# A change to a kernel

A Trainium2 kernel in raw Bass. Each change is traced through the code before it is run; then its result is given, and at the end why.

## The inputs

From the reference program:

~~~python
kernel_name = 'mk_gnn_preln_d4_gnn_r16_04ef42'
~~~

The reference program's inputs, by name, type and shape:

~~~text
x: float32 [3125, 64]
src: int32 [100000]
dst: int32 [100000]
edge_attr_64: float32 [100000, 64]
L0_gnn_Wl: float32 [64, 64]
L0_gnn_Wr: float32 [64, 64]
L0_gnn_att: float32 [1, 4, 16]
L0_gnn_W1: float32 [64, 128]
L0_gnn_b1: float32 [64]
L0_gnn_W2: float32 [64, 64]
L0_gnn_b2: float32 [64]
L1_gnn_W1: float32 [192, 64]
L1_gnn_b1: float32 [64]
L1_gnn_W2: float32 [192, 64]
L1_gnn_b2: float32 [64]
L2_gnn_W: float32 [64, 128]
L2_gnn_b: float32 [64]
L3_gnn_W_att: float32 [64, 512]
L3_gnn_att_src: float32 [8, 64]
L3_gnn_att_dst: float32 [8, 64]
L3_gnn_bias_att: float32 [64]
L3_gnn_W1: float32 [64, 128]
L3_gnn_b1: float32 [128]
L3_gnn_W2: float32 [128, 64]
L3_gnn_b2: float32 [64]
L3_gnn_ln1_g: float32 [64]
L3_gnn_ln1_b: float32 [64]
L3_gnn_ln2_g: float32 [64]
L3_gnn_ln2_b: float32 [64]
~~~

## The kernel

This version passes the check below. Parts that the changes do not touch are left out, as marked.

~~~python
import concourse.bass as bass
from concourse import mybir
from contextlib import ExitStack
import numpy as np
N, D, E = 3125, 64, 100000
P = 128
NC = -(-N // P)
NF = N // P
NR = N - NF * P
NP = NC * P
EP = 125
EC = E // EP
GT = 8
NG = E // (GT * P) + NC
NT = NG * GT
assert NG % 4 == 2 and NG <= P
NG0 = 2 * NG
SG = EC // (2 * GT)
HT = GT // 2
SR = NG // 4
ST = EC // (4 * HT) - SR
MID = (NG - 10) // 4
assert MID >= ST + 2 and (SR + ST) * 4 * HT == EC
REC = D + 2
EPS, SLOPE = 1e-5, 0.2
PM, DENC = 256, 448
# ... lines 27 to 32 stand in the diff
    ctx = ExitStack()
    with ctx:
        def sb(name, shape, dt=F):
            return ctx.enter_context(nc.sbuf_tensor(name, shape, dt))
        def ps(name, shape):
            return ctx.enter_context(nc.psum_tensor(name, shape, F))
        def sem(name):
            return ctx.enter_context(nc.semaphore(name))
        rec = nc.dram_tensor("rec_dram", (P * NT, REC), F).ap()
# ... lines 42 to 48 stand in the diff
        ones = sb("ones", [P, P])
        zrow = sb("zrow", [1, 512])
        onesb = sb("onesb", [P, 1], BF)
        tri = sb("tri", [P, P])
        triinc = sb("triinc", [P, P])
        ident = sb("ident", [P, P])
        identb = sb("identb", [P, P], BF)
# ... lines 56 to 61 stand in the diff
            v = arena[0:EP, k * EC:(k + 1) * EC]
            return v if dt == F else v.bitcast(dt)
        key_i = [cols(0, I), cols(1, I)]
        idf = [cols(2), cols(3)]
        lof = [cols(4), cols(5)]
        bkf = [cols(6), cols(7)]
        slot = [cols(8), cols(9)]
# ... lines 69 to 76 left out
        V3f = V3[:].rearrange("p t h d -> p (t h d)")
        at = [H3 * D]
        def under_V3(parts, *shape):
            size = int(np.prod(shape))
# ... lines 81 to 85 left out
        recst = V3f[0:EP, at[0]:at[0] + 2 * GT * REC].rearrange("p (q t f) -> p q t f", q=2, t=GT)
# ... lines 87 to 95 left out
        vdum = sb("vdum", [1, 4])
        G = sb("G", [P, 4, GT, D + H3])
        oh = sb("oh", [P, 4, GT, P])
        ohb = sb("ohb", [P, 2, GT, P], BF)
        ohT = sb("ohT", [P, 2, GT, P], BF)
# ... lines 101 to 109 left out
        sel3 = sb("sel3", [3 * H3, H3, P], BF)
        mx = sb("mx", [P, 2, H3])
        mn = sb("mn", [P, 2, H3])
        mnr = sb("mnr", [P, H3])
        mnp = sb("mnp", [P, 2, 3 * H3], BF)
        cr = sb("cr", [P, 2, H3])
# ... lines 116 to 121 stand in the diff
        AS = sb("AS", [P, NC, 2 * H3])
        Dn = arena2[:, 0:NC * H3]
        rden, rden0 = (arena2[:, k * NC * H3:(k + 1) * NC * H3].rearrange("p (c h) -> p c h", h=H3) for k in (2, 3))
        b1c0 = sb("b1c0", [D, 1]); b1c3 = sb("b1c3", [2 * D, 1])
# ... lines 126 to 138 left out
        SQ = arena2[:, 3328 + NC * D:3328 + 2 * NC * D].rearrange("p (c d) -> p c d", d=D)
# ... lines 140 to 143 left out
        TB3 = arena[:, 0:NC * (D + H3)].rearrange("p (c d) -> p c d", d=D + H3)
# ... lines 145 to 157 left out
        acc = ps("acc", [P, 4 * 512])
        accw = ps("accw", [P, 512])
        pu = ps("pu", [P, 512])
        pt = ps("pt", [P, 1024])
        ptb = pt[:, 0:512].bitcast(BF)
        psT = pt[:, 512:1024].bitcast(BF)
        names = """iota sel rcp jdone const keys v cnt tot tcol end gm ct ctab rows blank fill attr0 attr1 recst pd scat0 scat1 sst
            sscat0 sscat1 sscat2 sscat3 rob rld0 rld1 rld2 rld3 roh rmm vl slist x wts wtp wtc lnv lns tsrc tp tc lin ev tb up upc xp
# ... lines 166 to 178 stand in the diff
            with eng.Fori(1, n) as i:
                for q in range(2):
                    body(i, q, False)
        class Group:
            def __init__(self, i, t):
                self.g, self.r, self.q, self.turn = i * 4 + t, t % 4, t % 2, i + t // 4
        def after(eng, which, val):
            if not (isinstance(val, int) and val <= 0):
                eng.wait_ge(which, val)
        def quads(eng, n, body, begin=0, end=None):
            if begin == 0:
                for t in range(4):
                    body(Group(0, t))
            turns = n // 4 if end is None else end
            if turns > max(begin, 1):
                with eng.Fori(max(begin, 1), turns) as i:
                    for t in range(4):
                        body(Group(i, t))
            if end is None:
                for t in range(n % 4):
                    body(Group(n // 4, t))
        def pipe(eng, n, step, part=1, between=None, extra=None):
            def at(i, t, all_in=False):
# ... lines 202 to 221 left out
        def _(sp):
            sp.dma_start(key_i[0], t["dst"].rearrange("(p j) -> p j", p=EP)).then_inc(S["keys"], 16)
            sp.dma_start(key_i[1], t["src"].rearrange("(p j) -> p j", p=EP)).then_inc(S["keys"], 16)
# ... lines 225 to 227 left out
            at = 0
            for name, wd in (("L0_gnn_Wl", D), ("L0_gnn_Wr", D), ("L0_gnn_W1", 2 * D), ("L0_gnn_W2", D), ("L2_gnn_W", 2 * D)):
                sp.dma_start(wraw[:, at:at + wd], t[name]).then_inc(S["wts"], 16)
                at += wd
            for k in range(2):
# ... lines 233 to 236 left out
                sp.dma_start(attsd[:, k, :], t["L3_gnn_att_" + ("src", "dst")[k]].rearrange("h c -> (h c)").unsqueeze(0)
                             .to_broadcast([D, H3 * D])).then_inc(S["wts"], 16)
# ... lines 239 to 241 left out
            sp.dma_start(attb[:], t["L0_gnn_att"].rearrange("o h d -> o (h d)").to_broadcast([P, D])).then_inc(S["wts"], 16)
            for k, name in enumerate(("L0_gnn_b2", "L1_gnn_b1", "L1_gnn_b2", "L2_gnn_b", "L3_gnn_b2")):
                sp.dma_start(bias[:, k, :], t[name].unsqueeze(0)).then_inc(S["wts"], 16)
            for k, name in enumerate(("L3_gnn_bias_att", "L3_gnn_ln1_g", "L3_gnn_ln1_b", "L3_gnn_ln2_g", "L3_gnn_ln2_b")):
                sp.dma_start(lnb[:, k, :], t[name].unsqueeze(0).to_broadcast([P, D])).then_inc(S["wts"], 16)
            sp.dma_start(b1c0[:], t["L0_gnn_b1"].unsqueeze(1)).then_inc(S["wts"], 16)
            sp.dma_start(b1c3[:], t["L3_gnn_b1"].unsqueeze(1)).then_inc(S["wts"], 16)
            sp.wait_ge(S["blank"], 4)
            for k in range(2):
# ... lines 251 to 261 stand in the diff
                after(sp, S["rmm"], a.g - 3)
                sp.dma_start(G[:, a.r, :, 0:REC], recv[:, bass.ds(a.g * GT, GT), :]).then_inc(S[f"rld{a.r}"], 16)
            quads(sp, NG, recs)
            def table(k, n, src):
                sp.wait_ge(S["tsrc"], n)
                sp.dma_start(tab[k].rearrange("(c p) d -> p c d", p=P), src).then_inc(S["tb"], 16)
            def stage_gathers(x, n, R0, mid=None):
                def body(a):
                    after(sp, S[f"{x}g{a.r}"], (R0[a.r] + a.turn) * 16 * GT)
                    sp.dma_start(jst[:, a.r, :], jidx[:, bass.ds(a.g * GT, GT)]).then_inc(S[f"{x}j{a.r}"], 16)
                if mid is None:
                    quads(sp, n, body)
                    return
                quads(sp, n, body, 0, mid)
                for r in range(4):
                    sp.wait_ge(S[f"sscat{r}"], (SR + ST) * 16 * HT)
                sp.dma_start(slraw[:], slv).then_inc(S["slist"], 16)
                quads(sp, n, body, mid, mid + 2)
                sp.wait_ge(S["jdone"], 2)
                quads(sp, n, body, mid + 2)
# ... lines 282 to 291 stand in the diff
            sp.dma_start(out[NF * P:N, :], OUTN[0:NR, NF, :]).then_inc(S["out"], 16)
            sp.wait_ge(S["out"], 32)
# ... lines 294 to 299 stand in the diff
            gp.memset(X[:], 0.0).then_inc(S["x"], 1)
            gp.memset(blank[:], 0.0).then_inc(S["blank"], 1)
            gp.memset(slraw[:], 0.0).then_inc(S["blank"], 1)
            gp.wait_ge(S["blank"], 2)
            gp.memset(blank[:, :, D + 1:REC], -1.0).then_inc(S["blank"], 1)
            gp.memset(slraw[:, :, 1:2], -1.0).then_inc(S["blank"], 1)
            gp.wait_ge(S["const"], 2)
            gp.affine_select(out=tri[:], in_=ones[:], compare_op=ALU.is_gt, fill=0.0, base=0,
                             pattern=[[1, P]], channel_multiplier=-1).then_inc(S["const"], 1)
            gp.affine_select(out=triinc[:], in_=ones[:], compare_op=ALU.is_ge, fill=0.0, base=0,
                             pattern=[[1, P]], channel_multiplier=-1).then_inc(S["const"], 1)
            gp.affine_select(out=ident[:], in_=ones[:], compare_op=ALU.is_equal, fill=0.0, base=0,
                             pattern=[[1, P]], channel_multiplier=-1).then_inc(S["const"], 1)
            for n, (sel, H) in enumerate(((sel0, H0), (sel3, H3))):
                gp.memset(sel[:], 0.0).then_inc(S["sel"], 1)
                for k in range(3):
                    gp.wait_ge(S["sel"], 4 * n + k + 1)
                    gp.affine_select(out=sel[:], in_=sel[:], compare_op=ALU.not_equal, fill=1.0, base=-k * H,
                                     pattern=[[-1, H], [0, P]], channel_multiplier=1).then_inc(S["sel"], 1)
            gp.wait_ge(S["fill"], 16 * 3)
            def hold(sem_, val, count):
                gp.wait_ge(S["pd"], count)
                gp.wait_ge(sem_, val)
                nc.gpsimd.tensor_tensor(pdum[:, 1:2], pdum[:, 0:1], pdum[:, 0:1], ALU.add).then_inc(S["pd"], 1)
            def scatter_recs(i, q, first):
                hold(S[f"attr{q}"], (i + 1) * 16, i * 4 + 2 * q + 1)
                hold(S["recst"], (2 * i + q + 1) * 3, i * 4 + 2 * q + 2)
                for k in range(GT):
                    gp.indirect_dma_start(rec[:, :], bass.IndirectOffsetOnAxis(ap=rowst[:, q, k:k + 1], axis=0),
                                          recst[:, q, k, :], None).then_inc(S[f"scat{q}"], 16)
# ... lines 330 to 337 left out
            def gather(x, n, R0, k, wd, freed, scatters=0):
                gp.wait_ge(S["tb"], 16 * (k + 1))
                def rows(a, base, per):
                    at = base + a.g * per
                    hold(S[f"{x}j{a.r}"], (R0[a.r] + a.turn + 1) * 16, at)
                    which, val = freed(a)
                    if isinstance(val, int) and val <= 0:
                        which, val = S[f"{x}j{a.r}"], 16
                    hold(which, val, at + 1)
                    for j in range(GT):
                        gp.indirect_dma_start(G[:, a.r, j, 0:wd], None, tab[k][:, :],
                                              bass.IndirectOffsetOnAxis(ap=jst[:, a.r, j:j + 1], axis=0)).then_inc(S[f"{x}g{a.r}"], 16)
                def rows_and_scatter(a):
                    rows(a, held[0], 3)
                    scatter_s(a.g + 4 * SR, a.r, held[0] + a.g * 3 + 2)
                if scatters:
                    quads(gp, n, rows_and_scatter, 0, scatters)
                    held[0] += 4 * scatters
# ... lines 356 to 364 stand in the diff
            act.wait_ge(S["wtp"], 1)
            A.copy(WT[0:D, :, :], pt[0:D, 0:5 * D].rearrange("p (k d) -> p k d", d=D)).then_inc(S["wtc"], 1)
            for k in (2, 4):
                A.copy(WT[D:2 * D, k, :], pt[D:2 * D, k * D:(k + 1) * D]).then_inc(S["wtc"], 1)
            ntc, nln = [0], [0]
            def transposed(K, dst=None):
                for b in range(-(-NC // 4)):
# ... lines 372 to 374 left out
                    A.copy((T if dst is None else dst)[0:K, b * 512:b * 512 + m], pt[0:K, bank:bank + m]).then_inc(S["tc"], 1)
# ... lines 376 to 380 left out
            def ff_up(n0, func, K, b1):
                for g in range(8):
                    act.wait_ge(S["up"], n0 + g + 1)
                    A.activation(T2[0:K, g * 400:(g + 1) * 400], (pu, accw)[g % 2][0:K, 0:400], func, bias=b1[:]).then_inc(S["upc"], 1)
            sqrt_()
            transposed(D)
            act.wait_ge(S["rows"], 2)
            def stage(i, q, first):
# ... lines 389 to 394 stand in the diff
            pairs(act, SG, stage)
            for q in range(2):
                act.wait_ge(S[f"scat{q}"], SG * 16 * GT)
            def stage_s(s, r, turn):
                c = bass.ds(s * HT, HT)
                after(act, S[f"sscat{r}"], turn * 16 * HT)
                nc.scalar.copy(sst[:, r, :, 0:1], idf[0][:, c].unsqueeze(2)).then_inc(S["sst"], 1)
                nc.scalar.copy(sst[:, r, :, 1:2], lof[1][:, c].unsqueeze(2)).then_inc(S["sst"], 1)
                nc.scalar.copy(rowst[:, r, 0:HT], rowidx[1][:, c]).then_inc(S["sst"], 1)
            def rec_oh(a):
                act.wait_ge(S["roh"], a.g + 1)
                after(act, S["rmm"], a.g - 1)
                nc.scalar.copy(ohb[:, a.q], oh[:, a.r]).then_inc(S["rob"], 1)
# ... lines 408 to 414 left out
            def attention(x, n, H):
# ... lines 416 to 419 left out
                def step(z, a, b, c):
# ... lines 421 to 425 left out
                    if a:
                        act.wait_ge(S[x + "tr"], a.g + 1)
                        after(act, S[x + "pm"], a.g - 1)
                        src = ptb.rearrange("p (t n) -> p t n", n=P)
                        A.copy(ohT[:, a.q], src).then_inc(S[x + "oht"], 1)
                        after(act, S[x + "mx"], (a.g - 1) * H)
                        A.activation(pen[:, a.q], src, ACT.Copy, bias=-BIG, scale=BIG).then_inc(S[x + "pen"], 1)
# ... lines 433 to 437 left out
                    if a:
                        after(act, S[x + "ag"], a.g - 3)
                        A.copy(oh[:, a.r], ohb[:, a.q]).then_inc(S[x + "ohf"], 1)
# ... lines 441 to 482 left out
        def _(v):
            V = nc.vector
            n = [0]
            def link(ins):
                n[0] += 1
                ins.then_inc(S["v"], 1)
                v.wait_ge(S["v"], n[0])
# ... lines 490 to 496 left out
            v.wait_ge(S["keys"], 32)
# ... lines 498 to 504 left out
            base = n[0]
            with v.Fori(0, NC) as b:
                bs = iota[0:EP, bass.ds(b, 1)]
                for l in range(2):
                    V.tensor_scalar(mask[l], bkf[l], bs, 0.0, ALU.is_equal, ALU.add,
                                    accum_out=cnt[l][:, bass.ds(b, 1)]).then_inc(S["cnt"], 1)
# ... lines 511 to 523 left out
            for l in range(2):
                V.tensor_scalar(gmat[:, l, :], iota[0:NC, 0:NG], endc[:, l:l + 1], None, ALU.is_ge).then_inc(S["gm"], 1)
            v.wait_ge(S["ct"], 1)
            V.tensor_scalar(ctab[:, :], acc[0:1, 0:2 * NG], float(NC - 1), None, ALU.min).then_inc(S["ctab"], 1)
            with v.Fori(0, NC) as b:
                bs = iota[0:EP, bass.ds(b, 1)]
                for l in range(2):
                    V.tensor_scalar(mask[l], bkf[l], bs, None, ALU.is_equal).then_inc(S["vl"], 1)
                v.wait_ge(S["vl"], b * 7 + 2)
                for l in range(2):
                    V.tensor_tensor_scan(pos[l], sone, mask[l], off[l][:, bass.ds(b, 1)], ALU.mult, ALU.add).then_inc(S["vl"], 1)
                v.wait_ge(S["vl"], b * 7 + 4)
                V.memset(vdum[:, 0:1], 0.0).then_inc(S["vl"], 1)
                for l in range(2):
                    V.copy_predicated(slot[l], mask[l].bitcast(U), pos[l]).then_inc(S["vl"], 1)
                v.wait_ge(S["vl"], b * 7 + 7)
            for l in range(2):
                link(V.tensor_scalar(key_i[0], slot[l], -1.0, None, ALU.add))
                link(V.tensor_scalar(key_i[1], key_i[0], 7, None, ALU.logical_shift_right))
                link(V.tensor_scalar(key_i[0], key_i[0], 127, None, ALU.bitwise_and))
                link(V.tensor_copy(pos[0], key_i[0]))
# ... lines 545 to 550 stand in the diff
                link(V.tensor_scalar(st[:, 0, :], st[:, 0, :], 1.0 / D, None, ALU.mult))
                link(V.tensor_tensor(XC, src, st[:, 0, :].unsqueeze(2).to_broadcast([P, NC, D]), ALU.subtract))
                link(V.tensor_tensor(SQ, XC, XC, ALU.mult))
                link(V.tensor_reduce(st[:, 1, :], SQ, AX, ALU.add))
                V.tensor_scalar(st[:, 1, :], st[:, 1, :], 1.0 / D, EPS, ALU.mult, ALU.add).then_inc(S["lnv"], 1)
# ... lines 556 to 564 left out
            acc_n = acc[:, 0:NC * D].rearrange("p (c d) -> p c d", d=D)
# ... lines 566 to 578 left out
            V.memset(vdum[:, 0:1], 0.0).then_inc(S["ev"], 1)
            v.wait_ge(S["lin"], 1)
            link(V.tensor_copy(GL, acc_n))
            parts_of(GL, H0, D)
            link(V.memset(A0[:], 0.0))
# ... lines 584 to 589 stand in the diff
                V.tensor_copy(jidx[:, c].unsqueeze(2), G[:, a.r, :, D:D + 1]).then_inc(S["rcp"], 1)
                V.tensor_copy(iloc[:, c].unsqueeze(2), G[:, a.r, :, D + 1:REC]).then_inc(S["rcp"], 1)
                after(v, S["rmm"], a.g - 3)
                V.tensor_tensor(oh[:, a.r], iota1.unsqueeze(1).to_broadcast([P, GT, P]),
                                G[:, a.r, :, D + 1:REC].to_broadcast([P, GT, P]), ALU.is_equal).then_inc(S["roh"], 1)
            quads(v, NG, rec_tiles)
            v.wait_ge(S["rmm"], NG)
# ... lines 597 to 602 left out
            V.tensor_tensor(nbr_r[:], nbr_r[:], deg_b, ALU.mult).then_inc(S["ev"], 1)
            V.memset(vdum[:, 0:1], 0.0).then_inc(S["jdone"], 1)
            def second_list():
# ... lines 606 to 608 left out
                V.memset(vdum[:, 3:4], 0.0).then_inc(S["jdone"], 1)
            def chunk_of(g):
                return nc.values_load(ctab[0:1, bass.ds(g, 1)], engines=[mybir.EngineType.DVE], min_val=0, max_val=NC - 1,
                                      skip_runtime_bounds_check_because="the table is capped at the last chunk")
            def onehots(o, which, a):
                V.tensor_tensor(o, iotab[:].unsqueeze(1).to_broadcast([P, GT, P]),
                                iloc[:, bass.ds(a.g * GT, GT)].unsqueeze(2).to_broadcast([P, GT, P]),
                                ALU.is_equal).then_inc(which, 1)
            def attention(x, n, H):
# ... lines 618 to 621 left out
                def new_maximum(b):
# ... lines 623 to 628 left out
                    V.tensor_tensor(cr[:, b.q, 0:H], m, mn[:, b.q, 0:H], ALU.subtract).then_inc(S[x + "mn"], 1)
# ... lines 630 to 635 left out
                    V.tensor_tensor(mnr[:, 0:H], mn[:, b.q, 0:H], mp[0], ALU.subtract).then_inc(S[x + "mp"], 1)
                    V.tensor_tensor(mp[1], mn[:, b.q, 0:H], mp[0], ALU.subtract).then_inc(S[x + "mp"], 1)
                    v.wait_ge(S[x + "mp"], 4 * b.g + 3)
                    V.tensor_tensor(mp[2], mnr[:, 0:H], mp[1], ALU.subtract).then_inc(S[x + "mp"], 1)
                def step(z, a, b, c):
# ... lines 641 to 648 left out
                    def add_up():
# ... lines 650 to 652 left out
                        at = 2 * c.g
# ... lines 654 to 693 left out
                    if a:
# ... lines 695 to 719 left out
                        V.tensor_copy(p3[0], s3).then_inc(S[x + "sp"], 1)
                        v.wait_ge(S[x + "sp"], 4 * a.g + 1)
                        V.tensor_tensor(r3, s3, p3[0], ALU.subtract).then_inc(S[x + "sp"], 1)
                        V.tensor_tensor(p3[1], s3, p3[0], ALU.subtract).then_inc(S[x + "sp"], 1)
                        v.wait_ge(S[x + "sp"], 4 * a.g + 3)
                        V.tensor_tensor(p3[2], r3, p3[1], ALU.subtract).then_inc(S[x + "sp"], 1)
# ... lines 726 to 732 left out
                    if b:
# ... lines 734 to 738 left out
                        V.tensor_reduce(mne[:, 0:wd].rearrange("p (t h) -> p t h", h=H), pm, AX, ALU.add).then_inc(S[x + "d"], 1)
                        v.wait_ge(S[x + "d"], 3 * b.g + 1)
                        V.tensor_tensor(w_b, sc[:, b.q, 0:wd], mne[:, 0:wd], ALU.subtract).then_inc(S[x + "d"], 1)
# ... lines 742 to 761 left out
            for c in range(NC):
                last = V.tensor_tensor(CAT[:, c, 0:D].rearrange("p (h d) -> p h d", h=H0), A0v[:, c, :, 0:D // H0],
                                       rden0[:, c, 0:H0].unsqueeze(2).to_broadcast([P, H0, D // H0]), ALU.mult)
            last.then_inc(S["v"], 1)
            n[0] += 1
# ... lines 767 to 780 stand in the diff
                    link(V.tensor_tensor(CAT[:, :, D:2 * D], CAT[:, :, D:2 * D], Hn[:], ALU.subtract))
# ... lines 782 to 788 stand in the diff
                else:
                    link(V.tensor_tensor(XC, acc_n, hasin[:].unsqueeze(2).to_broadcast([P, NC, D]), ALU.mult))
# ... lines 791 to 797 stand in the diff
            link(V.tensor_copy(TB3[:, :, 0:D], Hn[:]))
            V.tensor_copy(TB3[:, :, D:D + H3], AS[:, :, 0:H3]).then_inc(S["tsrc"], 1)
            Mv = M[:].rearrange("p (c h) -> p c h", h=H3)
            parts_of(AS[:, :, H3:2 * H3], H3, H3)
# ... lines 802 to 808 stand in the diff
            v.wait_ge(S["init3"], 1)
            attention("d", NG, H3)
            Dv = Dn[:].rearrange("p (c h) -> p c h", h=H3)
            link(V.tensor_scalar(rden[:], Dv, 1e-16, None, ALU.add))
            link(V.reciprocal(rden[:], rden[:]))
            link(V.tensor_scalar(rden[:], rden[:], 1.0 / H3, None, ALU.mult))
            for c in range(NC):
                o = acc3[:, c * H3 * D:(c + 1) * H3 * D].rearrange("p (h d) -> p h d", d=D)
                V.tensor_tensor(o, o, rden[:, c, :].unsqueeze(2).to_broadcast([P, H3, D]), ALU.mult).then_inc(S["fac"], 1)
            v.wait_ge(S["fmm"], NC)
# ... lines 819 to 821 left out
            V.memset(vdum[:, 0:1], 0.0).then_inc(S["ev"], 1)
# ... lines 823 to 825 left out
            V.tensor_tensor(OUTN, X[:], Hn[:], ALU.add).then_inc(S["xp"], 1)
        @block.tensor
        def _(pe):
# ... lines 829 to 835 left out
            for l in range(2):
                o = pu[0:EP, 64 + 32 * l:64 + 32 * l + NC]
                nc.tensor.matmul(o, tri[0:EP, 0:EP], cnt[l][:], start=True, stop=False)
                last = nc.tensor.matmul(o, t128[:, l, :], tri[0:NC, 0:NC], start=False, stop=True)
            last.then_inc(S["end"], 1)
# ... lines 841 to 846 stand in the diff
                last = nc.tensor.transpose(pt[0:wd, k * D:(k + 1) * D], wraw[:, at:at + wd], ident[0:D, 0:D])
                at += wd
            last.then_inc(S["wtp"], 1)
# ... lines 850 to 877 left out
            def zero_acc():
                for k in range(4):
                    nc.tensor.matmul(acc[:, k * 512:(k + 1) * 512], zrow[0:1, 0:P], zrow[0:1, :], start=True, stop=True,
                                     skip_group_check=True)
# ... lines 882 to 886 left out
            transposes(Hn[:], D)
            product([(T, D, WT[0:D, 0, :])], D)
            pe.wait_ge(S["ev"], 2)
            product([(T, D, WT[0:D, 1, :])], D)
            pe.wait_ge(S["tsrc"], 1)
# ... lines 892 to 897 stand in the diff
                pe.wait_ge(S["rob"], a.g + 1)
                pe.wait_ge(S["roh"], a.g + 1)
                o, od = acc[:, bass.ds(chunk * D, D)], accw[:, bass.ds(chunk, 1)]
                for k in range(GT):
                    nc.tensor.matmul(o, oh[:, a.r, k, :], G[:, a.r, k, 0:D], start=False, stop=True, skip_group_check=True)
# ... lines 903 to 905 left out
            def attention(x, n, H, width):
# ... lines 907 to 909 left out
                def step(z, a, b, c):
# ... lines 911 to 916 left out
                    def own_rows():
                        at = chunk_of(a.g) * (3 * width)
# ... lines 919 to 932 left out
                    def gathered(k):
                        if H == H0:
                            left = V0[:, c.q, k].rearrange("p h e -> p (h e)")
                        else:
                            left = V3[:, k].rearrange("p h d -> p (h d)")
                            if k < GT - VA:
                                pe.wait_ge(S[x + "v"], (GT - VA) * c.g + k + 1)
                            else:
                                pe.wait_ge(S[x + "va"], VA * c.g + k - (GT - VA) + 1)
                        m = nc.tensor.matmul(accw[:, 0:H * HD], oh[:, c.r, k, :], left, start=k == 0, stop=k == GT - 1)
                        if k == GT - 1:
                            m.then_inc(S[x + "ag"], 1)
# ... lines 945 to 1000 left out
            hidden(WT[:, 2, :], 2 * D, 0)
            product([(T2, D, WT[0:D, 3, :])], D, 0)
            for r in range(3):
# ... lines 1004 to 1017 stand in the diff
                    transposes(nbr_r[:], D)
                if r < 2:
                    product([(T, 2 * D, W1a[:, r, :]), (NRT, D, W1b[:, r, :])], D, 1 + r)
# ... lines 1021 to 1025 left out
            pe.wait_ge(S["tsrc"], 5)
            pe.wait_ge(S["init3"], 1)
            attention("d", NG, H3, H3)
            for c in range(NC + 1):
                if c < NC:
                    pe.wait_ge(S["fac"], c + 1)
                    if c >= 2:
                        pe.wait_ge(S["ftc"], c - 1)
# ... lines 1034 to 1036 left out
                    last.then_inc(S["ftp"], 1)
                if c:
                    pe.wait_ge(S["ftc"], c)
# ... lines 1040 to 1042 left out
                    last.then_inc(S["fmm"], 1)
# ... lines 1044 to 1066 left out
~~~

## The check

Each version is built for the chip and then run in the instruction-level simulator with its race detector on. The run must end, and the outputs must be finite and agree with the reference within bounds. A version can fail by a data race, a semaphore race, a deadlock, NaN or inf, wrong values, a read of memory that it has not written, or a refusal by the build. The simulator fills memory that was never written with NaN and refuses most reads of bytes that still belong to an earlier tile.

## Change 1, to the kernel above

~~~diff
--- before.py
+++ after.py
@@ -27,6 +27,17 @@
 VA = 5
 BIG = 1e30
 H0, H3 = 4, 8
+LG = 11
+SW = 1 << LG
+KEYOFF = 13 << 20
+KEYINF = (NC << 20) + P
+BT = 16
+NB = 93
+MT = NB * BT
+CJ = NC + 3
+NFIL = NC * CJ
+KP = 80
+assert E // P + NC * NC + 3 * NC <= MT
 def build(nc, t, out):
     F, I, U, BF = mybir.dt.float32, mybir.dt.int32, mybir.dt.uint32, mybir.dt.bfloat16
     ALU, ACT, AX = mybir.AluOpType, mybir.ActivationFunctionType, mybir.AxisListType.X
@@ -42,7 +53,8 @@
         recv = rec.rearrange("(p t) f -> p t f", p=P)
         slist = nc.dram_tensor("slist_dram", (P * NT, 2), F).ap()
         slv = slist.rearrange("(p t) f -> p t f", p=P)
-        tab = [nc.dram_tensor(f"tab{k}_dram", (NP, w), F).ap() for k, w in enumerate((D, D, D, D, D + H3))]
+        tab = [nc.dram_tensor(f"tab{k}_dram", (NP, w), F).ap() for k, w in ((0, D), (1, D + H3))]
+        mt = nc.dram_tensor("mt_dram", (NB, P, BT * P), BF).ap()
         iota = sb("iota", [P, P])
         iota1 = iota[:, :]
         iotab = sb("iotab", [P, P], BF)
@@ -56,6 +68,11 @@
         jidx = sb("jidx", [P, 2 * NT], U)
         iloc = sb("iloc", [P, 2 * NT], BF)
         ctab = sb("ctab", [1, 2 * NG], I)
+        jtab = sb("jtab", [1, MT], I)
+        pidx_i = sb("pidx_i", [P, 8], I)
+        kcol = sb("kcol", [P, 1])
+        sgn = sb("sgn", [P, 8])
+        pads = sb("pads", [NC, 128])
         arena = sb("arena", [P, 13312])
         arena2 = sb("arena2", [P, 6628])
         def cols(k, dt=F):
@@ -116,6 +133,21 @@
         w = sb("w", [P, 2, GT * H3])
         V0 = sb("V0", [P, 2, GT, H0, D // H0 + 1])
         junk = sb("junk", [P, 2, GT * P], BF)
+        ohf_ = oh[:].rearrange("p r t n -> p (r t n)")
+        SB_ = [G[:].rearrange("p r t f -> p (r t f)")[:, 0:SW], ohf_[:, 0:SW]]
+        bkoh = ohf_.bitcast(BF)[0:EP, :].rearrange("p (q f) -> p q f", q=2)[:, :, 0:2 * KP * NC].rearrange("p q (l c b) -> p q l c b", l=2, b=NC)
+        KI = ohf_[:, 0:MT].bitcast(I)
+        KI2 = ohf_[:, SW:SW + MT].bitcast(I)
+        SL = G[:].rearrange("p r t f -> p (r t f)").bitcast(BF)[:, 0:MT]
+        DL = G[:].rearrange("p r t f -> p (r t f)").bitcast(BF)[:, MT:2 * MT]
+        mst = ohf_.bitcast(BF)[:, 2 * SW:4 * SW].rearrange("p (q f) -> p q f", q=2)
+        Dg = junk[0:NC].rearrange("p q f -> p (q f)").bitcast(F)[:, 0:NFIL]
+        kfm_i = arena2[:, 2200:2200 + NFIL].bitcast(I)
+        itab = arena2[0:1, 2112:2112 + MT // 4].bitcast(I)
+        kfm = arena2[:, 2200:2200 + NFIL]
+        mring = ohf_.bitcast(BF).rearrange("p (r t n) -> p r t n", r=4, n=P)
+        hsp = V3f.bitcast(BF)[:, 0:NC * 3 * D]
+        hspv = hsp.rearrange("p (c k d) -> p c k d", k=3, d=D)
         X = sb("X", [P, NC, D])
         Hn = sb("Hn", [P, NC, D])
         M = sb("M", [P, NC * H3])
@@ -166,13 +198,14 @@
             aoh aohf atr aoht apen aown au asp ast asc abc amx amn amp acr apm ad aw av aag aA
             doh dohf dtr doht dpen down du dsp dst dsc dbc dmx dmn dmp dcr dpm dd dw dv dva dag dA
             dden ddn coh cmm init3
-            fac ftp ftc fmm out""".split()
-        names += [f"{x}{k}{r}" for x in "acd" for k in "jg" for r in range(4)]
+            fac ftp ftc fmm out
+            bk bkm pdg pbc srt stp moh mmm mev mo0 mo1 ml0 ml1 ml2 ml3 pix""".split()
+        names += [f"{x}{k}{r}" for x in "ad" for k in "jg" for r in range(4)]
         S = {x: sem("s_" + x) for x in names}
         attr_v = t["edge_attr_64"].rearrange("(p j) d -> p j d", p=EP)
         block = ctx.enter_context(nc.Block())
         def turns_before(r):
-            return [r * len(range(k, NG, 4)) for k in range(4)]
+            return [r * len(range(k, NB, 4)) for k in range(4)]
         def pairs(eng, n, body):
             for q in range(2):
                 body(0, q, True)
@@ -251,11 +284,10 @@
                 sp.dma_start(recv[:, k * NT // 2:(k + 1) * NT // 2, :].rearrange("p (a b) f -> p a (b f)", b=GT),
                              blank[:].rearrange("p b f -> p (b f)").unsqueeze(1).to_broadcast([P, NG // 2, GT * REC])).then_inc(S["fill"], 16)
             sp.dma_start(slv, slraw[:]).then_inc(S["fill"], 16)
-            def attrs(i, q, first):
-                if not first:
-                    sp.wait_ge(S[f"scat{q}"], i * 16 * GT)
-                sp.dma_start(recst[:, q, :, 0:D], attr_v[:, bass.ds((i * 2 + q) * GT, GT), :]).then_inc(S[f"attr{q}"], 16)
-            pairs(sp, SG, attrs)
+            def matrices_out(a):
+                sp.wait_ge(S["mev"], 2 * a.g + 2)
+                sp.dma_start(mt[bass.ds(a.g, 1)].rearrange("o p f -> p (o f)"), mst[:, a.q, :]).then_inc(S[f"mo{a.q}"], 16)
+            quads(sp, NB, matrices_out)
             for q in range(2):
                 sp.wait_ge(S[f"scat{q}"], SG * 16 * GT)
             def recs(a):
@@ -282,10 +314,14 @@
             table(0, 1, GR)
             sp.wait_ge(S["jdone"], 1)
             stage_gathers("a", NG0, (0,) * 4, MID)
+            sp.wait_ge(S["aag"], NG0)
             for r in range(3):
-                table(1 + r, 2 + r, Hn[:])
-                stage_gathers("c", NG, turns_before(r))
-            table(4, 5, TB3)
+                def matrices_in(a):
+                    after(sp, S["cmm"], r * NB + a.g - 3)
+                    sp.dma_start(mring[:, a.r].rearrange("p t n -> p (t n)"), mt[bass.ds(a.g, 1)].rearrange("o p f -> p (o f)")
+                                 ).then_inc(S[f"ml{a.r}"], 16)
+                quads(sp, NB, matrices_in)
+            table(1, 5, TB3)
             stage_gathers("d", NG, (0,) * 4)
             sp.wait_ge(S["xp"], 1)
             sp.dma_start(out[0:NF * P, :].rearrange("(c p) d -> p c d", p=P), OUTN[:, 0:NF, :]).then_inc(S["out"], 16)
@@ -294,6 +330,8 @@
         @block.gpsimd
         def _(gp):
             gp.iota(iota_i[:], [[1, P]], base=0, channel_multiplier=0).then_inc(S["iota"], 1)
+            gp.iota(pidx_i[:, 7:8], [[0, 1]], base=0, channel_multiplier=1).then_inc(S["pix"], 1)
+            gp.iota(kfm_i, [[32, NC], [1, CJ]], base=0, channel_multiplier=0).then_inc(S["pix"], 1)
             gp.memset(ones[:], 1.0).then_inc(S["const"], 1)
             gp.memset(zrow[:], 0.0).then_inc(S["const"], 1)
             gp.memset(pdum[:], 0.0).then_inc(S["pd"], 1)
@@ -356,9 +394,7 @@
                 quads(gp, n, lambda a: rows(a, held[0], 2), scatters)
                 held[0] += 2 * n
             gather("a", NG0, (0,) * 4, 0, D, lambda a: (S["av"], a.g - 3), ST)
-            for r in range(3):
-                gather("c", NG, turns_before(r), 1 + r, D, lambda a: (S["cmm"], r * NG + a.g - 3))
-            gather("d", NG, (0,) * 4, 4, D + H3, lambda a: (S["dag"], a.g - 3))
+            gather("d", NG, (0,) * 4, 1, D + H3, lambda a: (S["dag"], a.g - 3))
         @block.scalar
         def _(act):
             A = nc.scalar
@@ -389,6 +425,7 @@
                 c = bass.ds((i * 2 + q) * GT, GT)
                 if not first:
                     act.wait_ge(S[f"scat{q}"], i * 16 * GT)
+                nc.scalar.dma_start(recst[:, q, :, 0:D], attr_v[:, c, :]).then_inc(S[f"attr{q}"], 16)
                 nc.scalar.copy(recst[:, q, :, D:D + 1], idf[1][:, c].unsqueeze(2)).then_inc(S["recst"], 1)
                 nc.scalar.copy(recst[:, q, :, D + 1:D + 2], lof[0][:, c].unsqueeze(2)).then_inc(S["recst"], 1)
                 nc.scalar.copy(rowst[:, q, :], rowidx[0][:, c]).then_inc(S["recst"], 1)
@@ -545,6 +582,46 @@
                 link(V.tensor_copy(pos[1], key_i[1]))
                 link(V.scalar_tensor_tensor(slot[l], pos[0], float(NT), pos[1], ALU.mult, ALU.add))
                 V.tensor_copy(rowidx[l][:], slot[l]).then_inc(S["rows"], 1)
+            def bucket_ones(i, q, first):
+                c = bass.ds((i * 2 + q) * KP, KP)
+                if not first:
+                    v.wait_ge(S["bkm"], i * 2 + q - 1)
+                for l in range(2):
+                    V.tensor_tensor(bkoh[:, q, l], iota[0:EP, 0:NC].unsqueeze(1).to_broadcast([EP, KP, NC]),
+                                    bkf[l][:, c].unsqueeze(2).to_broadcast([EP, KP, NC]), ALU.is_equal).then_inc(S["bk"], 1)
+            pairs(v, EC // (2 * KP), bucket_ones)
+            link(V.memset(SB_[0], float(KEYINF - KEYOFF)))
+            keys = SB_[0][0:EP, 0:EC]
+            link(V.scalar_tensor_tensor(keys, bkf[0], 32.0, bkf[1], ALU.mult, ALU.add))
+            link(V.scalar_tensor_tensor(keys, keys, 128.0, lof[0], ALU.mult, ALU.add))
+            link(V.tensor_scalar(keys, keys, 256.0, float(-KEYOFF), ALU.mult, ALU.add))
+            link(V.tensor_tensor(keys, keys, lof[1], ALU.add))
+            v.wait_ge(S["pix"], 2)
+            link(V.tensor_copy(kcol[:], pidx_i[:, 7:8]))
+            for q in range(7):
+                link(V.tensor_scalar(pidx_i[:, q:q + 1], pidx_i[:, 7:8], q, 1, ALU.logical_shift_right, ALU.bitwise_and))
+            link(V.tensor_copy(sgn[:, 0:7], pidx_i[:, 0:7]))
+            link(V.tensor_scalar(sgn[:, 0:7], sgn[:, 0:7], -2.0, 1.0, ALU.mult, ALU.add))
+            link(V.tensor_scalar(kfm, kfm_i, float(1 << 15), float(-(NC << 20)), ALU.mult, ALU.add))
+            v.wait_ge(S["bkm"], EC // KP)
+            count = pu[0:NC, 160:160 + NC]
+            tiles, ti, need = pads[:, 0:NC], pads[:, 32:32 + NC], pads[:, 64:64 + CJ]
+            row, row_i = pads[:, 96:100], pads[:, 100:104].bitcast(I)
+            link(V.tensor_scalar(ti, count, float(P - 1), None, ALU.add))
+            link(V.tensor_copy(tiles.bitcast(I), ti))
+            link(V.tensor_scalar(tiles.bitcast(I), tiles.bitcast(I), 7, None, ALU.logical_shift_right))
+            link(V.tensor_copy(ti, tiles.bitcast(I)))
+            link(V.scalar_tensor_tensor(need[:, 0:NC], ti, float(P), count, ALU.mult, ALU.subtract))
+            link(V.tensor_reduce(row[:, 0:1], ti, AX, ALU.add))
+            link(V.tensor_scalar(row[:, 1:2], row[:, 0:1], 3.0, None, ALU.add))
+            link(V.tensor_copy(row_i[:, 0:1], row[:, 1:2]))
+            link(V.tensor_scalar(row_i[:, 0:1], row_i[:, 0:1], 2, None, ALU.logical_shift_right))
+            link(V.tensor_copy(row[:, 1:2], row_i[:, 0:1]))
+            link(V.scalar_tensor_tensor(row[:, 2:3], row[:, 1:2], 4.0, row[:, 0:1], ALU.mult, ALU.subtract))
+            for m in range(3):
+                link(V.tensor_scalar(need[:, NC + m:NC + m + 1], row[:, 2:3], float(m), float(P), ALU.is_gt, ALU.mult))
+            V.tensor_tensor(Dg.rearrange("p (i j) -> p i j", j=CJ), ident[0:NC, 0:NC].unsqueeze(2).to_broadcast([NC, NC, CJ]),
+                            need.unsqueeze(1).to_broadcast([NC, NC, CJ]), ALU.mult).then_inc(S["pdg"], 1)
             nln = [0]
             def norm(dst, src, g=None, b=None):
                 link(V.tensor_reduce(st[:, 0, :], src, AX, ALU.add))
@@ -584,6 +661,92 @@
             V.memset(vdum[:, 0:1], 0.0).then_inc(S["ev"], 1)
             v.wait_ge(S["lin"], 2)
             V.tensor_copy(GR, acc_n).then_inc(S["tsrc"], 1)
+            v.wait_ge(S["pbc"], 1)
+            for h in range(2):
+                fill = SB_[0][:, EC + h * NFIL // 2:EC + (h + 1) * NFIL // 2]
+                link(V.scalar_tensor_tensor(fill, pt[:, h * 512:h * 512 + NFIL // 2], kcol[:, 0:1], kfm[:, h * NFIL // 2:(h + 1) * NFIL // 2],
+                                            ALU.is_gt, ALU.mult))
+                link(V.tensor_scalar(fill, fill, float(KEYINF - KEYOFF), None, ALU.add))
+            at, turned = [0], [0]
+            def compare(dist, size):
+                src, dst = SB_[at[0]], SB_[1 - at[0]]
+                def halves(buf, lo, step):
+                    if size is None:
+                        return buf.rearrange("p (g k d) -> p g k d", k=2, d=dist)[:, :, lo, :]
+                    both = buf.rearrange("p (o r g k d) -> p o r g k d", r=2, g=size // (2 * dist), k=2, d=dist)
+                    return [both[:, :, r, :, lo if r == 0 or not step else 1 - lo, :] for r in range(2)]
+                if size is None:
+                    V.tensor_tensor(halves(dst, 0, 0), halves(src, 0, 0), halves(src, 1, 0), ALU.min).then_inc(S["v"], 1)
+                    V.tensor_tensor(halves(dst, 1, 0), halves(src, 0, 0), halves(src, 1, 0), ALU.max).then_inc(S["v"], 1)
+                    n[0] += 2
+                else:
+                    for op, k in ((ALU.min, 0), (ALU.max, 1)):
+                        o, a, b = halves(dst, k, 1), halves(src, 0, 0), halves(src, 1, 0)
+                        for r in range(2):
+                            V.tensor_tensor(o[r], a[r], b[r], op).then_inc(S["v"], 1)
+                            n[0] += 1
+                at[0] = 1 - at[0]
+                v.wait_ge(S["v"], n[0])
+            def signed(k):
+                buf = SB_[at[0]]
+                link(V.tensor_scalar(buf, buf, sgn[:, k - LG:k - LG + 1], None, ALU.mult))
+            def turn_over(k=None):
+                V.memset(vdum[:, 0:1], 0.0).then_inc(S["srt"], 1)
+                dst = SB_[1 - at[0]]
+                for q in range(4):
+                    v.wait_ge(S["stp"], 4 * turned[0] + q + 1)
+                    o, i = dst[:, q * 512:(q + 1) * 512], acc[:, q * 512:(q + 1) * 512]
+                    if k is None:
+                        V.tensor_copy(o, i).then_inc(S["v"], 1)
+                    else:
+                        V.tensor_scalar(o, i, sgn[:, k - LG:k - LG + 1], None, ALU.mult).then_inc(S["v"], 1)
+                    n[0] += 1
+                v.wait_ge(S["v"], n[0])
+                turned[0] += 1
+                at[0] = 1 - at[0]
+            for k in range(1, LG + 8):
+                if k == LG:
+                    signed(k)
+                if k > LG:
+                    turn_over()
+                    for q in reversed(range(k - LG)):
+                        compare(1 << q, 1 << (k - LG) if k < LG + 7 else None)
+                    turn_over(k if k < LG + 7 else None)
+                for q in reversed(range(min(k, LG))):
+                    compare(1 << q, 1 << k if k < LG else None)
+                if LG <= k < LG + 7:
+                    signed(k)
+            V.memset(vdum[:, 0:1], 0.0).then_inc(S["srt"], 1)
+            v.wait_ge(S["stp"], 4 * turned[0] + 4)
+            link(V.tensor_scalar(KI.rearrange("p (g b) -> p b g", b=BT), acc[:, :].rearrange("p (b g) -> p b g", g=P)[:, :, 0:NB],
+                                 float(KEYOFF), None, ALU.add))
+            link(V.tensor_scalar(KI2, KI, 255, None, ALU.bitwise_and))
+            link(V.tensor_copy(SL, KI2))
+            link(V.tensor_scalar(KI2, KI, 8, 127, ALU.logical_shift_right, ALU.bitwise_and))
+            link(V.tensor_copy(DL, KI2))
+            link(V.tensor_scalar(jtab[:], KI[0:1, :], 15, 31, ALU.logical_shift_right, ALU.bitwise_and))
+            link(V.tensor_scalar(jtab[:], jtab[:], NC - 1, None, ALU.min))
+            link(V.tensor_scalar(itab, KI[0:1, :].rearrange("o (g k) -> o g k", k=4)[:, :, 0], 20, None, ALU.logical_shift_right))
+            link(V.tensor_scalar(itab, itab, NC - 1, None, ALU.min))
+            def matrix_ones(u, q):
+                after(v, S["mmm"], u - 1)
+                for o, lo in ((ohT, SL), (ohb, DL)):
+                    V.tensor_tensor(o[:, q], iotab[:].unsqueeze(1).to_broadcast([P, GT, P]),
+                                    lo[:, bass.ds(u * GT, GT)].unsqueeze(2).to_broadcast([P, GT, P]), ALU.is_equal).then_inc(S["moh"], 1)
+            def matrix_kept(u, q, slot, uses):
+                v.wait_ge(S["mmm"], u + 1)
+                after(v, S[f"mo{slot}"], uses * 16)
+                V.tensor_copy(mst[:, slot, q * GT * P:(q + 1) * GT * P], acc[:, q * GT * P:(q + 1) * GT * P]).then_inc(S["mev"], 1)
+            def matrices(a):
+                matrix_ones(a.g * 2, 0)
+                if not (isinstance(a.g, int) and a.g == 0):
+                    matrix_kept(a.g * 2 - 1, 1, 1 - a.q, (a.turn - a.r // 4) * 2 + a.r // 2 - 1 if a.q else a.turn * 2 + a.r // 2 - 1)
+                matrix_ones(a.g * 2 + 1, 1)
+                matrix_kept(a.g * 2, 0, a.q, a.turn * 2 + a.r // 2)
+            quads(v, NB, matrices)
+            matrix_kept(2 * NB - 1, 1, (NB - 1) % 2, (NB - 1) // 2)
+            for q in range(2):
+                v.wait_ge(S[f"mo{q}"], 16 * len(range(q, NB, 2)))
             def rec_tiles(a):
                 v.wait_ge(S[f"rld{a.r}"], (a.turn + 1) * 16)
                 c = bass.ds(a.g * GT, GT)
@@ -767,14 +930,15 @@
             V.tensor_copy(CAT[:, :, D:2 * D], Hn[:]).then_inc(S["ev"], 1)
             v.wait_ge(S["lin"], 3)
             link(V.tensor_tensor(X[:], X[:], acc_n, ALU.add))
+            def split_rows():
+                link(V.tensor_copy(hspv[:, :, 0, :], Hn[:]))
+                link(V.tensor_tensor(SQ, Hn[:], hspv[:, :, 0, :], ALU.subtract))
+                link(V.tensor_copy(hspv[:, :, 1, :], SQ))
+                V.tensor_tensor(hspv[:, :, 2, :], SQ, hspv[:, :, 1, :], ALU.subtract).then_inc(S["tsrc"], 1)
             norm(Hn[:], X[:])
-            V.memset(vdum[:, 0:1], 0.0).then_inc(S["tsrc"], 1)
+            split_rows()
             for r in range(3):
-                def gathered(a):
-                    after(v, S["cmm"], r * NG + a.g - 3)
-                    onehots(oh[:, a.r], S["coh"], a)
-                quads(v, NG, gathered)
-                v.wait_ge(S["cmm"], (r + 1) * NG)
+                v.wait_ge(S["cmm"], (r + 1) * NB)
                 link(V.tensor_copy(CAT[:, :, 0:D], Hn[:]))
                 link(V.tensor_tensor(CAT[:, :, D:2 * D], acc_n, deg_b, ALU.mult))
                 if r == 2:
@@ -782,7 +946,8 @@
                 V.memset(vdum[:, 0:1], 0.0).then_inc(S["ev"], 1)
                 v.wait_ge(S["lin"], 4 + r)
                 if r == 0:
-                    V.tensor_scalar(Hn[:], acc_n, 0.0, None, ALU.max).then_inc(S["tsrc"], 1)
+                    link(V.tensor_scalar(Hn[:], acc_n, 0.0, None, ALU.max))
+                    split_rows()
                     continue
                 if r == 1:
                     link(V.tensor_scalar(XC, acc_n, 0.0, None, ALU.max))
@@ -791,7 +956,7 @@
                 link(V.tensor_tensor(X[:], X[:], XC, ALU.add))
                 norm(Hn[:], X[:])
                 if r == 1:
-                    V.memset(vdum[:, 0:1], 0.0).then_inc(S["tsrc"], 1)
+                    split_rows()
             V.memset(vdum[:, 0:1], 0.0).then_inc(S["ev"], 1)
             v.wait_ge(S["lin"], 7)
             link(V.tensor_copy(AS[:], acc[:, 0:NC * 2 * H3].rearrange("p (c h) -> p c h", h=2 * H3)))
@@ -802,7 +967,7 @@
             link(V.tensor_tensor(Mv, AS[:, :, 0:H3], AS[:, :, H3:2 * H3], ALU.add))
             link(V.scalar_tensor_tensor(Mv, Mv, SLOPE, Mv, ALU.mult, ALU.max))
             link(V.memset(Dn[:], 1.0))
-            v.wait_ge(S["tb"], 16 * 5)
+            v.wait_ge(S["tb"], 16 * 2)
             for h in range(H3):
                 last = V.tensor_copy(acc3.rearrange("p (c h d) -> p c h d", h=H3, d=D)[:, :, h, :], Hn[:])
             last.then_inc(S["init3"], 1)
@@ -841,6 +1006,13 @@
             pe.wait_ge(S["gm"], 2)
             last = nc.tensor.matmul(acc[0:1, 0:2 * NG], ones[0:NC, 0:1], gmat[:, :, :].rearrange("p l t -> p (l t)"), start=True, stop=True)
             last.then_inc(S["ct"], 1)
+            def bucket_count(i, q, first):
+                pe.wait_ge(S["bk"], 4 * i + 2 * q + 2)
+                for k in range(KP):
+                    last = nc.tensor.matmul(pu[0:NC, 160:160 + NC], bkoh[:, q, 0, k, :], bkoh[:, q, 1, k, :],
+                                            start=first and q == 0 and k == 0, stop=True, skip_group_check=True)
+                last.then_inc(S["bkm"], 1)
+            pairs(pe, EC // (2 * KP), bucket_count)
             pe.wait_ge(S["wts"], 16 * 31)
             at = 0
             for k, wd in enumerate((D, D, 2 * D, D, 2 * D)):
@@ -892,6 +1064,33 @@
             def chunk_of(g):
                 return nc.values_load(ctab[0:1, bass.ds(g, 1)], engines=[mybir.EngineType.PE], min_val=0, max_val=NC - 1,
                                       skip_runtime_bounds_check_because="the table is capped at the last chunk")
+            pe.wait_ge(S["pdg"], 1)
+            for h in range(2):
+                last = nc.tensor.matmul(pt[:, h * 512:h * 512 + NFIL // 2], ones[0:NC, :], Dg[:, h * NFIL // 2:(h + 1) * NFIL // 2],
+                                        start=True, stop=True)
+            last.then_inc(S["pbc"], 1)
+            at = 0
+            for k in range(15):
+                pe.wait_ge(S["srt"], k + 1)
+                if k % 2 == 0:
+                    at = (at + (LG * (LG + 1) // 2 if k == 0 else 1 + LG)) % 2
+                else:
+                    at = (at + 1 + (k + 1) // 2) % 2
+                for b in range(16):
+                    last = nc.tensor.transpose(acc[:, b * P:(b + 1) * P], SB_[at][:, b * P:(b + 1) * P], ident[:])
+                    if b % 4 == 3:
+                        last.then_inc(S["stp"], 1)
+            def matrix_mm(a):
+                for q in range(2):
+                    u = a.g * 2 + q
+                    pe.wait_ge(S["moh"], u * 2 + 2)
+                    after(pe, S["mev"], u - 1)
+                    for k in range(GT):
+                        last = nc.tensor.matmul(acc[:, (q * GT + k) * P:(q * GT + k + 1) * P], ohT[:, q, k, :], ohb[:, q, k, :],
+                                                start=True, stop=True)
+                    last.then_inc(S["mmm"], 1)
+            quads(pe, NB, matrix_mm)
+            pe.wait_ge(S["mev"], 2 * NB)
             zero_acc()
             def rec_mm(a):
                 chunk = chunk_of(a.g)
@@ -1004,14 +1203,19 @@
                 pe.wait_ge(S["tsrc"], 2 + r)
                 zero_acc()
                 def mean_mm(a):
-                    chunk = chunk_of(a.g)
-                    pe.wait_ge(S["coh"], r * NG + a.g + 1)
-                    pe.wait_ge(S[f"cg{a.r}"], (turns_before(r)[a.r] + a.turn + 1) * 16 * GT)
-                    o = acc[:, bass.ds(chunk * D, D)]
-                    for k in range(GT):
-                        last = nc.tensor.matmul(o, oh[:, a.r, k, :], G[:, a.r, k, 0:D], start=False, stop=True, skip_group_check=True)
+                    pe.wait_ge(S[f"ml{a.r}"], (turns_before(r)[a.r] + a.turn + 1) * 16)
+                    for g in range(BT // 4):
+                        chunk = nc.values_load(itab[0:1, bass.ds(a.g * (BT // 4) + g, 1)], engines=[mybir.EngineType.PE], min_val=0, max_val=NC - 1,
+                                               skip_runtime_bounds_check_because="the table is capped at the last chunk")
+                        o = acc[:, bass.ds(chunk * D, D)]
+                        for k in range(4):
+                            rows = nc.values_load(jtab[0:1, bass.ds(a.g * BT + g * 4 + k, 1)], engines=[mybir.EngineType.PE], min_val=0,
+                                                  max_val=NC - 1, skip_runtime_bounds_check_because="the table is capped at the last chunk")
+                            for m in range(3):
+                                last = nc.tensor.matmul(o, mring[:, a.r, g * 4 + k, :], hsp[:, bass.ds(rows * (3 * D) + m * D, D)],
+                                                        start=False, stop=True, skip_group_check=True)
                     last.then_inc(S["cmm"], 1)
-                quads(pe, NG, mean_mm)
+                quads(pe, NB, mean_mm)
                 pe.wait_ge(S["ev"], 5 + r)
                 transposes(CAT, 2 * D)
                 if r == 0:
~~~

### Trace

1. Hunks in order.
   - Constants LG=11, SW=2048, BT=16, NB=93, MT=1488, KP=80.
   - DRAM `tab` shrinks to two tensors; `mt` is added.
   - SBUF gains `jtab`, `pidx_i`, `kcol`, `sgn`, `pads`. Views `SB_`, `bkoh`, `KI`, `SL`, `mst`, `mring`, `hsp`, `kfm`, `itab` are laid over `G`, `oh`, `V3`, `junk`, `arena2`.
   - Semaphores `bk`…`ml3`, `pix` are added; the `c` gather set goes; `turns_before` uses NB.
   - SP: `attrs` is replaced by `matrices_out`; three `table`/`stage_gathers` rounds become `matrices_in`.
   - Pool: two iotas added, three gathers removed. ACT issues the attribute DMA.
   - Vector: bucket counts, sort, matrices, `split_rows`. PE: `bucket_count`, pad broadcast, sort transposes, `matrix_mm`, new `mean_mm`.

2. Sizes. NC=25, CJ=28, NFIL=700, EC=800. The assert gives 781+625+75=1481 <= 1488. `G` has 4*8*72=2304 floats, so `SB_[0]` (2048) fits. `oh` has 4096 floats; `SB_[1]`, `mst` (floats 2048 to 4095) and `mring` (8192 bf16) fit. `hsp` takes 4800 bf16, or 2400 floats. The new named tensors add about 6.5 KB per partition; the total cannot be formed from the printed lines. The placement of `XC` and others in `arena2` beside `kfm` (2200) and `itab` (2112) is left out.

3. Bucket counts. `v.wait_ge(S["bkm"], i * 2 + q - 1)`: at i=1, q=0 it needs 1, the reader of slot 0 in turn 0. At i=4, q=1 it needs 8, the reader of group 7. PE waits `4 * i + 2 * q + 2`, both halves of the group. Five turns cover 800 columns, and `start` is true once only. `v.wait_ge(S["bkm"], EC // KP)` waits for 10 before `count` is read. The handoff holds.

4. Are the keys exact? The term before the offset is at most (24*32+24)*128+127=101503, times 256, less 13<<20. That result is a multiple of 256. Adding `lof[1]` stays below 2^24. KEYINF-KEYOFF is (12<<20)+128, also below. A fill key is i<<20 + j<<15 + 128, so its source low part is 128 and matches no column of `iotab`: a zero row. `need` rounds each bucket to 128 and each row of tiles to a multiple of four. Values are sound.

5. Sort buffers. Vector does 55 compares for k=1..10 and 11 for k=11, total 66; PE has `LG * (LG + 1) // 2`=66, so `at`=0. For k=12, one turn plus one compare; PE index 1 adds 1+1. Index 2 adds 1+11. Seven levels with two turns make 14 indices, and the final read makes 15, as `range(15)`. `stp` waits run 4*turned+q+1, bank by bank; PE cannot rewrite `acc` before the next `srt`. The direction bits agree: k=12 flips on partition bit 1, as `sgn[:, 1]`; k=17 uses size 64, and 2*64=128.

6. Matrix building. PE before unit u waits `mev` >= u-1, so unit u-2 was evacuated from the same half of `acc`. Vector waits `mmm` >= u-1 before refilling the one-hots. For odd g, the `uses` argument of the second half of group g-1 is one too small. Is `mst` then overwritten early? The first half of that same group already waited `a.turn * 2 + a.r // 2` on the same slot, so nothing is lost. The tail uses slot 0 with 46, correct. Vector then waits for all `mo` counts (47 and 46 stores) before `rec_tiles`, so `mt` is stored before the rounds load it.

7. Attribute DMA on ACT: `act.wait_ge(S[f"scat{q}"], i * 16 * GT)` precedes it, and Pool holds on `attr{q}` >= (i+1)*16. One DMA is in flight per semaphore. SP reaches `recs` after the last `mev`, when Vector no longer reads `SL` or `DL` in `G`.

8. Table counts. `tsrc` is 1 for `GR`, then 2, 3, 4 by `split_rows` and 5 for `TB3`. PE waits 2+r. `tb` reaches 32, which `gather("d", ..., 1, ...)` and the init wait both use. Vector waits `(r + 1) * NB` on `cmm` before rewriting `hsp`.

9. The ring load is next. `sp.wait_ge(S["aag"], NG0)` orders the first loads behind the attention reads of `oh`. Within round 0, group 4 waits `cmm` >= 1 (group 0 read), group 50 waits 47 (group 46 read), and group 92 waits 89 (group 88 read). Inside a round the slot reuse is right.

10. Does it hold over a round boundary? The slot is `a.r` = g%4 and restarts at 0 each round, while NB=93 is 1 mod 4. Group 92 of round 0 lives in slot 0. Round 1's group 0 also writes slot 0, after `after(sp, S["cmm"], r * NB + a.g - 3)` = 90. Count 90 means groups 0 to 89 were multiplied; slot 0's reader is group 92, which brings the count to 93. The removed `table(1 + r, 2 + r, Hn[:])` contained `sp.wait_ge(S["tsrc"], n)`, which came only after Vector saw the whole round's `cmm`. Nothing on SP now replaces it.

11. Follow it. SP issues group 92 into `mring[:, 0]` at count 89 and round 1's group 0 into the same bytes at count 90. No wait on `ml0` lies between. The Trainium skill's DMA page says two DMAs on one queue are not ordered in their writes and that only the completion semaphore orders them. So two writes overlap without order, and PE's reads of slot 0 for group 92, after groups 90 and 91, have no order with the second write either. PE's wait of `24 * 16` on `ml0` can also be filled partly by the later DMA's increments, a secondary semaphore fault. Round 2's group 0 repeats it: wait 183, needed 186.

12. Neighbouring slots: round 1 group 1 waits 91, slot 1's last reader is group 89 (90). Group 2 waits 92, reader group 90 (91). Group 3 waits 93, reader group 91 (92). Only slot 0 is broken.

13. Weighing: earlier phases close as far as printed. The unordered DMA write into ring slot 0, against the group 92 load and its matmuls, exists on every schedule because no wait covers it. The shared `ml0` count is a companion of the same reuse, and wrong sums would come after it. The forecast is a data race on `mring` slot 0 at the start of the second mean round.

Verdict before the run: it fails with a data race (chance of passing: 5 in 100).

### Result

The version failed with a data race.

~~~text
RaceCondition: Single-core race (core 0)
WRITE(oh) without proper synchronization with prior op WRITE(oh) that updates s_ml0 to 384, but this WRITE only waited on s_ml0 >= 368. Both are SDMA packets (numbered per (queue, engine) ring, over the whole run, in the order their producers registered them): prior is packets on HWDGE queue of SP (qSPDynamicHW) engines 0,1,2,3,4,5,6,7,8,9,10,11,12,13,14,15 (#589 on engine 0); current is packets on HWDGE queue of SP (qSPDynamicHW) engines 0,1,2,3,4,5,6,7,8,9,10,11,12,13,14,15 (#590 on engine 0): same ring (engine 0), but no packet from #589 up to (not including) #590 carries DMB or WB, and a b [cut]
Prior Instruction I-435 :  SP DMACopy wait:S[s_cmm]>=89 out=[dt.bfloat16@oh_set:[[8192, 128], [1, 2048]]] in=[dt.bfloat16@mt_dram_set+24117248:[[2048, 128], [1, 2048]]] queue=qSPDynamicHW mode=Copy oob_is_err=True cce_op=AluOpType.bypass single_packet=False ant_dge_precooked=True  update:S[s_ml0]+=16
Current Instruction I-437 :  SP DMACopy wait:S[s_cmm]>=90 out=[dt.bfloat16@oh_set:[[8192, 128], [1, 2048]]] in=[dt.bfloat16@mt_dram_set:[[2048, 128], [1, 2048]]] queue=qSPDynamicHW mode=Copy oob_is_err=True cce_op=AluOpType.bypass single_packet=False ant_dge_precooked=True  update:S[s_ml0]+=16
~~~

## Trying a fix

Step 10 found this, and step 11 the two loads. Prior I-435 waits `s_cmm` >= 89 and raises `s_ml0` to 384; current I-437 waits `s_cmm` >= 90. The message is cut after the ring clause. Each later round must wait for `r * NB` before its first load.

~~~diff
--- before.py
+++ after.py
@@ -321,4 +321,5 @@
                     sp.dma_start(mring[:, a.r].rearrange("p t n -> p (t n)"), mt[bass.ds(a.g, 1)].rearrange("o p f -> p (o f)")
                                  ).then_inc(S[f"ml{a.r}"], 16)
+                after(sp, S["cmm"], r * NB)
                 quads(sp, NB, matrices_in)
             table(1, 5, TB3)
~~~

Counts 93 and 186 are reached only after PE has waited for group 92's full load on `ml0` and multiplied it, so the next load into slot 0 follows both. No deadlock arises: those matmuls need only loads already issued and `tsrc`, which Vector raises without SP. The patch adds no space and no increment. What remains is the unrun part: later rounds, the `d` attention, and left-out placements beside `itab` and `hsp`. Chance of passing: 85 in 100.

The patched version gave wrong values.

~~~text
output 0 (3125, 64): relative error 4.061e-02 (under 2e-2 is asked for); farthest at (2491, 24): 1.1381092071533203 for -0.08718007802963257
~~~

### A second try, on top of the first

The first fault is gone and one that it hid now shows: the run ends with wrong sums, and step 4's "Values are sound" holds only for offset keys. Vector computes in fp32, which by the Trainium skill's VectorE page is exact only below 2^24. The line that writes `KI` adds `float(KEYOFF)` back. From destination chunk 16 on, the key reaches 16 << 20 = 2^24, where fp32 steps by 2, so an odd source low part moves by one: 1 becomes 0, 3 becomes 4. `SL` then names a wrong source row. The farthest output, row 2491, lies in chunk 19. The low part must be taken before the addition. `DL`, `jtab` and `itab` may follow it: a low part of at most 128, moved by one, carries into no bit from 8 up.

~~~diff
--- before.py
+++ after.py
@@ -721,7 +721,8 @@
             v.wait_ge(S["stp"], 4 * turned[0] + 4)
             link(V.tensor_scalar(KI.rearrange("p (g b) -> p b g", b=BT), acc[:, :].rearrange("p (b g) -> p b g", g=P)[:, :, 0:NB],
-                                 float(KEYOFF), None, ALU.add))
+                                 0.0, None, ALU.add))
             link(V.tensor_scalar(KI2, KI, 255, None, ALU.bitwise_and))
             link(V.tensor_copy(SL, KI2))
+            link(V.tensor_scalar(KI, KI, float(KEYOFF), None, ALU.add))
             link(V.tensor_scalar(KI2, KI, 8, 127, ALU.logical_shift_right, ALU.bitwise_and))
             link(V.tensor_copy(DL, KI2))
~~~

Offset keys lie within 2^24 and convert to int32 exactly. `KEYOFF` is a multiple of 256, so `& 255` gives the true low part, negative keys included. Later shifts still see non-negative integers. The new step is one linked in-place operation, counted in `n[0]`, with no new space. The risk is a further value fault in the sort or in left-out placements, though an error of 4 percent suits odd sources in chunks 16 to 24 alone. Chance of passing: 88 in 100.

The patched version passed the check.

The last run confirms the readout repair: of the two versions only the second, with its two edits, gives right values. The patched version was not run on a chip. It cures both faults. "`SL` then names a wrong source row" fails for 127, which becomes 128 and names none.

## Why change 1 failed

Before change 1, the per-round `table(1 + r, 2 + r, Hn[:])` held SP on `tsrc` until the previous round's multiplications were over. The change removed that wait.

The deciding rule is in the message and the Trainium skill's DMA page: one queue does not order two DMAs' writes; for these two loads on SP the completion semaphore has to. A chip could be harmed: round 1's matrix may overwrite group 92's before or while PE reads it, or the writes may mix. Not run.

The second fault's rule is that each bit field must be taken from a value in which fp32 rounding has left that field unchanged, at the readout as well. An offset subtracted before the sort protects the keys only until the whole key is formed again. The removed gathers took their row numbers from `jidx`, which never passed through such a packed key.

The trace in hindsight. Steps 10 and 11 decided the first failure; their counts hold.

Step 4 is false: "Values are sound". It tested the key only with the offset subtracted. The largest real key at the readout would be 101428*256+52 = 25965620, above 2^24 = 16777216. Step 13's "earlier phases close as far as printed" falls with it. The run after the first try showed this fault on its own, with the race gone.

The companion `ml0` count in step 11 is ordered by the same round wait: in the patched version SP issues a round's first load only after PE has passed its last `ml0` wait of the round before. Step 2 left the `arena2` neighbours open on left-out lines; the passing run shows no clash there.

To carry over. When a ring is refilled over several rounds and a per-round wait is removed, compute the slot and its last reader across the boundary. Where the slots restart at 0 each round, a wait that counts back by the ring depth names that reader only if the round length is a multiple of the depth. When an offset keeps packed keys below 2^24, check the line that adds it back as well.
